# A change to a kernel

A Trainium2 kernel in Tile for eight cores. Each change is traced through the code before it is run; then its result is given, and at the end why.

## The reference

~~~python
import numpy as np
import jax
import jax.numpy as jnp
def _softmax(x, axis=-1):
    return jax.nn.softmax(x, axis=axis)
def _gelu(x):
    return jax.nn.gelu(x, approximate=True)
def _silu(x):
    return jax.nn.silu(x)
def _sigmoid(x):
    return jax.nn.sigmoid(x)
def _layernorm(x, axis=-1, eps=1e-05):
    m = jnp.mean(x, axis=axis, keepdims=True)
    v = jnp.var(x, axis=axis, keepdims=True)
    return (x - m) / jnp.sqrt(v + eps)
def _scatter_add(tgt, idx, src, axis=0):
    return tgt.at[idx].add(src)
def _segment_sum(src, seg, n):
    return jax.ops.segment_sum(src, seg, n)
kernel_name = 'mk_vit_tower_d1_tok_img2048_r4_a6f3b7'
def setup_float32(seed: int=0):
    np.random.seed(seed)
    _w = jnp.asarray
    def _rec_inputs():
        import jax
        import jax.numpy as jnp
        _rk = jax.random.key(0)
        x = -0.00286756 + 0.998052 * jax.random.normal(jax.random.fold_in(_rk, 1), (16, 192, 64, 2), jnp.float32)
        return x
    x = _rec_inputs()
    def _L0_tok_setup():
        import jax, jax.numpy as jnp
        import numpy as np
        H = 192
        N = 64
        CH = 1
        NSSM = 192
        L_VAL = 512
        key = jax.random.key(0)
        k_dt, k_C = jax.random.split(key, 2)
        log_dt = np.log(0.001) + jax.random.uniform(k_dt, (H,), dtype=jnp.float32) * (np.log(0.1) - np.log(0.001))
        B_ri = jnp.concatenate([jnp.ones((NSSM, N, 1), jnp.float32), jnp.zeros((NSSM, N, 1), jnp.float32)], axis=-1)
        inv_A_real = jnp.full((NSSM, N), np.log(0.5), dtype=jnp.float32)
        A_imag = jnp.tile(np.pi * jnp.arange(N, dtype=jnp.float32)[None, :], (NSSM, 1))
        C_ri = jax.random.normal(k_C, (CH, H, N, 2), dtype=jnp.float32)
        return {'log_dt': log_dt, 'B_ri': B_ri, 'inv_A_real': inv_A_real, 'A_imag': A_imag, 'C_ri': C_ri, 'L': L_VAL}
    _L0_tok_all = _L0_tok_setup()
    _L0_tok_in = {k: v for k, v in _L0_tok_all.items() if k in ('log_dt', 'B_ri', 'inv_A_real', 'A_imag')}
    del _L0_tok_all
    def _L0_attn_setup():
        import jax, jax.numpy as jnp
        import numpy as np
        B, S, HID = (1, 1024, 512)
        NH, NKV, D = (16, 4, 128)
        QPG = NH // NKV
        GROUP = (QPG + 2) * D
        TOTAL = NKV * GROUP
        key = jax.random.key(0)
        k0, k1, k2 = jax.random.split(key, 3)
        x = jax.random.normal(k0, (B, S, HID), dtype=jnp.float32)
        weight_qkv = jax.random.normal(k1, (TOTAL, HID), dtype=jnp.float32) * 0.02
        weight_proj = jax.random.normal(k2, (HID, NH * D), dtype=jnp.float32) * 0.02
        return {'x': x, 'weight_qkv': weight_qkv, 'weight_proj': weight_proj}
    _L0_attn_all = _L0_attn_setup()
    _L0_attn_in = {k: v for k, v in _L0_attn_all.items() if k in ('weight_qkv', 'weight_proj')}
    del _L0_attn_all
    def _L0_ffn_setup():
        import jax, jax.numpy as jnp
        import numpy as np
        TOP_K = 8
        key = jax.random.key(0)
        k1, k2, k3 = jax.random.split(key, 3)
        B, S, H, E = (4, 1024, 512, 64)
        hidden_states = jax.random.normal(k1, (B, S, H), dtype=jnp.float32)
        router_weight = jax.random.normal(k2, (E, H), dtype=jnp.float32)
        router_bias = jnp.zeros((E,), dtype=jnp.float32)
        expert_bias = jax.random.normal(k3, (E, H), dtype=jnp.float32) * 0.1
        return {'hidden_states': hidden_states, 'router_weight': router_weight, 'router_bias': router_bias, 'expert_bias': expert_bias}
    _L0_ffn_all = _L0_ffn_setup()
    _L0_ffn_in = {k: v for k, v in _L0_ffn_all.items() if k in ('router_weight', 'router_bias', 'expert_bias')}
    del _L0_ffn_all
    return {'x': x, 'L0_tok_log_dt': _L0_tok_in['log_dt'], 'L0_tok_B_ri': _L0_tok_in['B_ri'], 'L0_tok_inv_A_real': _L0_tok_in['inv_A_real'], 'L0_tok_A_imag': _L0_tok_in['A_imag'], 'L0_attn_weight_qkv': _L0_attn_in['weight_qkv'], 'L0_attn_weight_proj': _L0_attn_in['weight_proj'], 'L0_ffn_router_weight': _L0_ffn_in['router_weight'], 'L0_ffn_router_bias': _L0_ffn_in['router_bias'], 'L0_ffn_expert_bias': _L0_ffn_in['expert_bias']}
def reference_float32(x, L0_tok_log_dt, L0_tok_B_ri, L0_tok_inv_A_real, L0_tok_A_imag, L0_attn_weight_qkv, L0_attn_weight_proj, L0_ffn_router_weight, L0_ffn_router_bias, L0_ffn_expert_bias):
    import jax
    import jax.numpy as jnp
    def _L0_tok_ref(log_dt, B_ri, inv_A_real, A_imag, C_ri, L):
        import jax, jax.numpy as jnp
        import numpy as np
        H = 192
        N = 64
        CH = 1
        NSSM = 192
        L_VAL = 512
        dt = jnp.exp(log_dt)
        A = -jnp.exp(inv_A_real) + 1j * A_imag
        rep = H // A.shape[0]
        A = jnp.tile(A, (rep, 1))
        B = B_ri[..., 0] + 1j * B_ri[..., 1]
        B = jnp.tile(B, (rep, 1))[None]
        C = C_ri[..., 0] + 1j * C_ri[..., 1]
        C = (B[:, None, :, :] * C).reshape(-1, H, N)
        dtA = A * dt[:, None]
        C = C * (jnp.exp(dtA) - 1.0) / A
        ell = jnp.arange(L, dtype=jnp.float32)
        V = jnp.exp(dtA[:, :, None] * ell)
        K = 2.0 * jnp.einsum('chn,hnl->chl', C, V).real
        return K.astype(jnp.float32)
    def _L0_attn_ref(x, weight_qkv, weight_proj):
        import jax, jax.numpy as jnp
        import numpy as np
        B, S, HID = (1, 1024, 512)
        NH, NKV, D = (16, 4, 128)
        QPG = NH // NKV
        GROUP = (QPG + 2) * D
        TOTAL = NKV * GROUP
        b, s, _ = x.shape
        qkv = jnp.einsum('bsh,ph->bsp', x, weight_qkv).reshape(b, s, NKV, GROUP)
        q = qkv[..., :QPG * D].reshape(b, s, NKV, QPG, D)
        k = qkv[..., QPG * D:(QPG + 1) * D]
        v = qkv[..., (QPG + 1) * D:]
        scale = 1.0 / jnp.sqrt(jnp.float32(D))
        scores = jnp.einsum('bsgqd,btgd->bgqst', q, k) * scale
        causal = jnp.tril(jnp.ones((s, s), dtype=bool))
        scores = jnp.where(causal, scores, jnp.finfo(scores.dtype).min)
        attn = jax.nn.softmax(scores, axis=-1)
        out = jnp.einsum('bgqst,btgd->bsgqd', attn, v)
        out = out.reshape(b, s, NH * D)
        return jnp.einsum('bse,he->bsh', out, weight_proj)
    def _L0_ffn_ref(hidden_states, router_weight, router_bias, expert_bias):
        import jax, jax.numpy as jnp
        import numpy as np
        TOP_K = 8
        B, S, H = hidden_states.shape
        flat = hidden_states.reshape(B * S, H)
        logits = jnp.einsum('th,eh->te', flat, router_weight) + router_bias
        scores = jax.nn.softmax(logits, axis=-1)
        topk_w, topk_idx = jax.lax.top_k(scores, TOP_K)
        gathered_bias = expert_bias[topk_idx]
        out = flat * jnp.sum(topk_w, axis=-1, keepdims=True) + jnp.einsum('tk,tkh->th', topk_w, gathered_bias)
        return out.reshape(B, S, H)
    h = _L0_tok_ref(L0_tok_log_dt, L0_tok_B_ri, L0_tok_inv_A_real, L0_tok_A_imag, x, 512)
    h = h + _L0_attn_ref(_layernorm(h, axis=-1), L0_attn_weight_qkv, L0_attn_weight_proj)
    h = h + _L0_ffn_ref(_layernorm(h, axis=-1), L0_ffn_router_weight, L0_ffn_router_bias, L0_ffn_expert_bias)
    return h
_drawn_inputs = setup_float32
def setup_float32(seed=0):
    import zlib
    import numpy as np
    out = dict(_drawn_inputs(seed))
    spreads = {'L0_tok_inv_A_real': (-0.6931471824645996, 0.2), 'L0_ffn_router_bias': (0.0, 2.0)}
    factors = {}
    for name, (base, spread) in spreads.items():
        noise = np.random.default_rng([zlib.crc32(name.encode()), seed]).standard_normal(out[name].shape)
        drawn = base * np.exp(spread * noise) if base else spread * noise
        out[name] = jnp.asarray(drawn.astype(out[name].dtype))
    for name, factor in factors.items():
        out[name] = (out[name] * factor).astype(out[name].dtype)
    return out
def setup_inputs():
    return {k: jnp.asarray(v).astype(jnp.bfloat16) for k, v in setup_float32(0).items()}
def reference(**inputs):
    out = reference_float32(**{k: v.astype(jnp.float32) for k, v in inputs.items()})
    return jax.tree.map(lambda v: v.astype(jnp.bfloat16), out)
~~~

## The kernel

This version passes the check below.

~~~python
import math
from contextlib import ExitStack
import ml_dtypes
import numpy as np
from concourse import mybir
from concourse.kernels.custom_comms.mesh import tile_mesh_alltoall_device, tile_mesh_allgather_device
F32 = mybir.dt.float32
I32 = mybir.dt.int32
I16 = mybir.dt.int16
BF16 = mybir.dt.bfloat16
ACT = mybir.ActivationFunctionType
ALU = mybir.AluOpType
AX = mybir.AxisListType
NCORE = 8
B, H, N, L = 16, 192, 64, 512
HL = H // NCORE
CB = B // NCORE
TOK = CB * H
NA = L // 128
NH, NKV, D = 16, 4, 128
E_ = 64
GROUPS = [list(range(8))]
TWO_PI = 2.0 * math.pi
SIN_SCALE = TWO_PI * (1.0 - 1e-6) / 65536.0
NEG = -1.0e30
EPS = 1e-5
def input_shard_spec():
    ax = ("core_a", "core_b", "hbm")
    return {
        "x": (None, ax, None, None),
        "L0_tok_log_dt": (ax,),
        "L0_tok_B_ri": (ax, None, None),
        "L0_tok_inv_A_real": (ax, None),
        "L0_tok_A_imag": (ax, None),
        "L0_attn_weight_qkv": (ax, None),
        "L0_attn_weight_proj": (None, ax),
    }
NW = HL * 128
NG = 2 * HL * NA
B1, B0 = 8, 16
HM = 16
NM = HM * (B1 + B0)
ND = (HL - HM) * 128
KF, KR = 100, 56
MAGIC = 12582912.0
MAGIC_TURN = MAGIC * 65536.0
def _tables():
    bf = ml_dtypes.bfloat16
    df = np.zeros((KF, NW + NG), np.float32)
    dr = np.zeros((KR, NM + NG + ND), np.float32)
    for h in range(HL):
        for piece in range(3):
            row = 32 * piece + h
            df[row, h * 128 : (h + 1) * 128] = np.arange(128) - 64
            for g in range(2):
                o = g * HL * NA + h * NA
                df[row, NW + o : NW + o + NA] = 128.0 * np.arange(NA) + 64
        for piece in range(2):
            row = 32 * piece + h
            if h < HM:
                dr[row, h * B1 : (h + 1) * B1] = B0 * np.arange(B1)
                o = HM * B1 + h * B0
                dr[row, o : o + B0] = np.arange(B0)
            else:
                o = NM + NG + (h - HM) * 128
                dr[row, o : o + 128] = np.arange(128)
            for g in range(2):
                o = g * HL * NA + h * NA
                dr[row, NM + o : NM + o + NA] = 128.0 * np.arange(NA)
    df[96, :NW] = 1.0
    df[97, NW : NW + HL * NA] = 1.0
    df[98, NW + HL * NA :] = 1.0
    df[99, :NW] = 1.0
    off = np.zeros((128, 128), np.float32)
    q = 16384.0
    off[96, :64] = q
    off[97, :64], off[97, 64:] = q, 2 * q
    off[98, :64], off[98, 64:] = 2 * q, -q
    off[99] = MAGIC
    ident = np.eye(128, dtype=np.float32)
    i = np.arange(128)
    mask0 = np.where(i[None, :] <= i[:, None], 0.0, NEG)
    mask1 = np.where(np.arange(64)[None, :] <= (i % 64)[:, None], 0.0, NEG)
    consts = np.concatenate([ident, off, mask0, mask1], axis=1)
    return df.astype(bf), dr.astype(bf), consts.astype(bf)
def kernel(tc, ins, outs):
    nc = tc.nc
    out = outs[0]
    df_np, dr_np, consts_np = _tables()
    df_d = nc.inline_tensor(df_np)
    dr_d = nc.inline_tensor(dr_np)
    consts_d = nc.inline_tensor(consts_np)
    x, log_dt, B_ri = ins["x"], ins["L0_tok_log_dt"], ins["L0_tok_B_ri"]
    invA, A_im = ins["L0_tok_inv_A_real"], ins["L0_tok_A_imag"]
    wqkv, wproj = ins["L0_attn_weight_qkv"], ins["L0_attn_weight_proj"]
    wr, rb, eb = ins["L0_ffn_router_weight"], ins["L0_ffn_router_bias"], ins["L0_ffn_expert_bias"]
    V, G, A, T = nc.vector, nc.gpsimd, nc.scalar, nc.tensor
    with ExitStack() as st:
        const = st.enter_context(tc.tile_pool(name="const", bufs=1))
        big = st.enter_context(tc.tile_pool(name="big", bufs=1))
        psum = st.enter_context(tc.psum_pool(name="psum", bufs=1))
        ssm_cm = tc.tile_pool(name="ssm", bufs=1)
        ssm = ssm_cm.__enter__()
        def ps(shape, dt, tag, name):
            return psum.tile(shape, dt, tag=tag, bufs=2, name=name)
        par = ssm.tile([HL, 4, 2, N], BF16, name="par")
        ldt_b = ssm.tile([HL, 1], BF16, name="ldt_b")
        bri = ssm.tile([HL, N, 2], BF16, name="bri")
        cst = const.tile([128, 448], BF16, name="cst")
        df = ssm.tile([KF, NW + NG], BF16, name="df")
        dr = ssm.tile([KR, NM + NG + ND], BF16, name="dr")
        xin = ssm.tile([128, 3, N, 2], BF16, name="xin")
        wq_nat = ssm.tile([128, 3, 512], BF16, name="wq_nat")
        wp_nat = const.tile([128, 4, 256], BF16, name="wp_nat")
        wr_nat = const.tile([E_, 512], BF16, name="wr_nat")
        rb_t = const.tile([1, E_], BF16, name="rb_t")
        eb_t = const.tile([E_, 512], BF16, name="eb_t")
        nc.sync.dma_start(out=par[:, 0], in_=A_im[:, :].unsqueeze(1).broadcast_to([HL, 2, N]))
        A.dma_start(out=ldt_b[:], in_=log_dt[:].unsqueeze(1))
        nc.sync.dma_start(out=par[:, 1], in_=invA[:, :].unsqueeze(1).broadcast_to([HL, 2, N]))
        A.dma_start(out=cst[:], in_=consts_d[:, :])
        nc.sync.dma_start(out=dr[:], in_=dr_d[:, :])
        A.dma_start(out=bri[:], in_=B_ri[:, :, :])
        nc.sync.dma_start(out=wq_nat[:], in_=wqkv[:, :].rearrange("(j p) f -> p j f", p=128))
        nc.sync.dma_start(out=df[:], in_=df_d[:, :])
        nc.sync.dma_start(
            out=xin[:].rearrange("p j n r -> p j (n r)"),
            in_=x[:, :, :, :].rearrange("c h n r -> (c h) (n r)").rearrange("(j p) f -> p j f", p=128),
        )
        nc.sync.dma_start(out=wp_nat[:], in_=wproj[:, :].rearrange("(m p) e -> p m e", p=128))
        nc.sync.dma_start(out=wr_nat[:], in_=wr[:, :])
        nc.sync.dma_start(out=rb_t[:], in_=rb[:].unsqueeze(0))
        nc.sync.dma_start(out=eb_t[:], in_=eb[:, :])
        ident = cst[:, 0:128]
        mask0 = cst[:, 256:384]
        mask1 = cst[:, 384:448]
        epst = const.tile([128, 1], F32, name="epst")
        G.memset(epst[:], EPS)
        lr = ssm.tile([KR, 128], BF16, name="lr")
        G.memset(lr[:], 0.0)
        onesd = const.tile([128, 128], BF16, name="onesd")
        G.memset(onesd[:], 1.0 / L)
        ones = const.tile([1, 128], BF16, name="ones")
        G.memset(ones[:], 1.0)
        pb = []
        for i in range(2):
            t = const.tile([128, 4, CB, 64], BF16, name=f"pb{i}")
            G.memset(t[:], 0.0)
            pb.append(t)
        order = tc.manual_schedule(
            engines={mybir.EngineType.PE, mybir.EngineType.DVE, mybir.EngineType.Activation}
        )
        order.__enter__()
        warm = ssm.tile([1, 1], F32, name="warm")
        A.activation(warm[:], epst[0:1], ACT.Exp)
        P2 = [HL, 2 * N]
        dt = ssm.tile([HL, 1], F32, name="dt")
        A.activation(dt[:], ldt_b[:], ACT.Exp)
        eA = ssm.tile(P2, F32, name="eA")
        A.activation(eA[:], par[:, 1].rearrange("h d n -> h (d n)"), ACT.Exp)
        ldx = ssm.tile(P2, BF16, name="ldx")
        V.tensor_copy(ldx[:], ldt_b[:].broadcast_to(P2))
        lf = ssm.tile([128, 128], BF16, name="lf")
        V.tensor_copy(lf[:], cst[:, 128:256])
        f, fr, re = (ssm.tile(P2, F32, name=n) for n in ("f", "fr", "re"))
        V.tensor_scalar(re[:], eA[:], dt[:], -1.0, op0=ALU.mult, op1=ALU.mult)
        V.tensor_scalar(f[:], par[:, 0].rearrange("h d n -> h (d n)"), dt[:], 65536.0 / TWO_PI, op0=ALU.mult, op1=ALU.mult)
        rrem = ssm.tile(P2, F32, name="rrem")
        G.tensor_copy(lr[0:HL], re[:])
        G.tensor_tensor(rrem[:], re[:], lr[0:HL], op=ALU.subtract)
        G.tensor_copy(lr[32 : 32 + HL], rrem[:])
        V.tensor_scalar(fr[:], f[:], MAGIC_TURN, MAGIC_TURN, op0=ALU.add, op1=ALU.subtract)
        V.tensor_tensor(fr[:], f[:], fr[:], op=ALU.subtract)
        rem = fr
        for piece in range(3):
            view = lf[32 * piece : 32 * piece + HL, :]
            V.tensor_copy(view, rem[:])
            if piece < 2:
                nxt = ssm.tile(P2, F32, name=f"rem{piece}")
                V.tensor_tensor(nxt[:], rem[:], view, op=ALU.subtract)
                rem = nxt
        for r in range(2):
            G.tensor_copy(par[:, 2 + r], bri[:, :, r].unsqueeze(1).broadcast_to([HL, 2, N]))
        prT = ps([128, 5, HL], BF16, "o", "prT")
        T.transpose(prT[:, 4], ldx[:], ident[:HL, :HL])
        for j in (1, 0, 2, 3):
            T.transpose(prT[:, j], par[:, j].rearrange("h d n -> h (d n)"), ident[:HL, :HL])
        def small(name, k=1, dtp=F32):
            return ssm.tile([128, k, HL] if k > 1 else [128, HL], dtp, name=name)
        dtT, eAT, pT = small("dtT"), small("eAT"), small("pT", 3)
        A.activation(dtT[:], prT[:, 4], ACT.Exp)
        A.activation(eAT[:], prT[:, 1], ACT.Exp)
        V.tensor_copy(pT[:, 0], prT[:, 0])
        V.tensor_copy(pT[:, 1:3], prT[:, 2:4])
        aimT, bT = pT[:, 0], pT[:, 1:3]
        yi = small("yi", 2, I32)
        reT = small("reT")
        V.tensor_tensor(reT[:], eAT[:], dtT[:], op=ALU.mult)
        V.scalar_tensor_tensor(yi[:, 0], aimT, 65536.0 / TWO_PI, dtT[:], op0=ALU.mult, op1=ALU.mult)
        V.scalar_tensor_tensor(yi[:, 1], aimT, 32768.0 / TWO_PI, dtT[:], op0=ALU.mult, op1=ALU.mult)
        th = small("th")
        A.activation(th[:], reT[:], ACT.Tanh, scale=-0.5)
        den, a2 = small("den"), small("a2")
        G.tensor_tensor(den[:], eAT[:], eAT[:], op=ALU.mult)
        G.tensor_tensor(a2[:], aimT, aimT, op=ALU.mult)
        G.tensor_tensor(den[:], den[:], a2[:], op=ALU.add)
        mm = ssm.tile([128, NM], F32, name="mm")
        gmag = ssm.tile([128, NG], F32, name="gmag")
        mag = ssm.tile([128, HL, B1, B0], BF16, name="mag")
        magf = mag[:].rearrange("p h b c -> p (h b c)")
        for o, n, dst in (
            (0, NM, mm[:]),
            (NM, NG, gmag[:]),
            (NM + NG, 512, magf[:, HM * 128 : HM * 128 + 512]),
            (NM + NG + 512, 512, magf[:, HM * 128 + 512 :]),
        ):
            pr = ps([128, 512], F32, "q", "pr")
            T.matmul(pr[:, :n], lr[:], dr[:, o : o + n], start=True, stop=True)
            A.activation(dst, pr[:, :n], ACT.Exp)
        m1 = mm[:, 0 : HM * B1].rearrange("p (h b) -> p h b", h=HM)
        m0 = mm[:, HM * B1 :].rearrange("p (h b) -> p h b", h=HM)
        for i in range(4):
            hs = slice(4 * i, 4 * i + 4)
            G.tensor_tensor(
                mag[:, hs],
                m1[:, hs].unsqueeze(3).broadcast_to([128, 4, B1, B0]),
                m0[:, hs].unsqueeze(2).broadcast_to([128, 4, B1, B0]),
                op=ALU.mult,
            )
        def low16(ap):
            return ap.bitcast(I16)[..., ::2]
        sn = ssm.tile([128, NW], BF16, name="sn")
        wst = ssm.tile([128, NW], BF16, name="wst")
        def phase(o, n):
            pf = ps([128, 512], F32, "s", "pf")
            T.matmul(pf[:, :n], lf[0:KF, :], df[:, o : o + n], start=True, stop=True)
            return pf
        def sine(i):
            pf = phase(i * 512, 512)
            A.activation(sn[:, i * 512 : (i + 1) * 512], low16(pf[:]), ACT.Sin, scale=SIN_SCALE)
        def weight(i):
            s = slice(i * 512, (i + 1) * 512)
            V.tensor_tensor(wst[:, s], magf[:, s], sn[:, s], op=ALU.mult)
        pfg = phase(NW, NG)
        ti = ssm.tile([128, NG], I32, name="ti")
        V.tensor_copy(ti[:], pfg[:, :NG])
        A.preload_act_table(ACT.Sin)
        syh = small("syh", 2)
        A.activation(
            syh[:].rearrange("p k h -> p (k h)"),
            low16(yi[:].rearrange("p k h -> p (k h)")),
            ACT.Sin,
            scale=SIN_SCALE,
        )
        gsin = ssm.tile([128, NG], F32, name="gsin")
        A.activation(gsin[:], low16(ti[:]), ACT.Sin, scale=SIN_SCALE)
        sine(0)
        wq_mine = ssm.tile([128, NA, 384], BF16, name="wq_mine")
        for half in range(2):
            tp = ps([128, 2, 512], BF16, "t", "tp")
            for k in range(2):
                for j in range(3):
                    a = half * 2 + k
                    T.transpose(tp[:, k, j * 128 : (j + 1) * 128], wq_nat[:, j, a * 128 : (a + 1) * 128], ident)
            V.tensor_copy(wq_mine[:, half * 2 : half * 2 + 2], tp[:, :, 0:384])
        wqT = big.tile([128, NCORE, NA, 384], BF16, name="wqT")
        tile_mesh_allgather_device(
            tc,
            wqT[:].rearrange("p r a e -> p r (a e)"),
            wq_mine[:].rearrange("p a e -> p (a e)"),
            "R p f -> S p R f",
            replica_groups=GROUPS,
        )
        sine(1)
        cT = []
        for r in range(2):
            ct = ps([128, 3, 128], BF16, "o", "ct")
            for j in range(3):
                dup = ssm.tile([128, 2, N], BF16, tag="dup", bufs=3, name="dup")
                G.tensor_copy(dup[:], xin[:, j, :, r].unsqueeze(1).broadcast_to([128, 2, N]))
                T.transpose(ct[:, j, :], dup[:].rearrange("p d n -> p (d n)"), ident)
            cs = ssm.tile([128, B, HL], BF16, name=f"cs{r}")
            A.copy(cs[:].rearrange("p c h -> p (c h)"), ct[:].rearrange("p j q -> p (j q)"))
            cT.append(cs)
        for i in range(2, 6):
            sine(i)
        A.preload_act_table_set("natural_log_exp_and_others")
        p, s2, t0 = small("p"), small("s2"), small("t0")
        sy, sh = syh[:, 0], syh[:, 1]
        V.tensor_scalar(p[:], th[:], 1.0, None, op0=ALU.add)
        V.scalar_tensor_tensor(den[:], th[:], 1.0, den[:], op0=ALU.subtract, op1=ALU.mult)
        V.reciprocal(den[:], den[:])
        def b2(ap):
            return ap.unsqueeze(1).broadcast_to([128, 2, HL])
        e1 = small("e1", 2)
        ma, mb, pp, bb, qq = small("ma", 2), small("mb", 2), small("pp", 2), small("bb", 2), small("qq", 2)
        V.scalar_tensor_tensor(bb[:], bT, 2.0, b2(den[:]), op0=ALU.mult, op1=ALU.mult)
        V.scalar_tensor_tensor(s2[:], sh, 2.0, sh, op0=ALU.mult, op1=ALU.mult)
        V.tensor_tensor(e1[:, 1], p[:], sy, op=ALU.mult)
        V.tensor_tensor(t0[:], s2[:], p[:], op=ALU.mult)
        gs = ssm.tile([128, 2, HL, NA], F32, name="gs")
        V.tensor_tensor(gs[:].rearrange("p g h a -> p (g h a)"), gmag[:], gsin[:], op=ALU.mult)
        V.scalar_tensor_tensor(e1[:, 0], th[:], 2.0, t0[:], op0=ALU.mult, op1=ALU.subtract)
        V.tensor_tensor(ma[:], e1[:], b2(eAT[:]), op=ALU.mult)
        V.tensor_tensor(mb[:], e1[:], b2(aimT), op=ALU.mult)
        V.tensor_tensor(pp[:, 0], ma[:, 0], mb[:, 1], op=ALU.subtract)
        V.tensor_tensor(pp[:, 1], mb[:, 0], ma[:, 1], op=ALU.add)
        V.tensor_tensor(ma[:], pp[:], b2(bb[:, 0]), op=ALU.mult)
        V.tensor_tensor(mb[:], pp[:], b2(bb[:, 1]), op=ALU.mult)
        V.tensor_tensor(qq[:, 0], ma[:, 0], mb[:, 1], op=ALU.subtract)
        V.tensor_tensor(qq[:, 1], mb[:, 0], ma[:, 1], op=ALU.add)
        xr = ssm.tile([128, 2, HL, NA], F32, name="xr")
        xi = ssm.tile([128, 2, HL, NA], F32, name="xi")
        g12 = ssm.tile([128, 2, HL, NA], F32, name="g12")
        for dst, k in ((xr, 0), (xi, 1)):
            V.tensor_tensor(
                dst[:],
                gs[:],
                qq[:, k].unsqueeze(1).unsqueeze(3).broadcast_to([128, 2, HL, NA]),
                op=ALU.mult,
            )
        V.tensor_tensor(g12[:, 0], xr[:, 0], xi[:, 1], op=ALU.add)
        V.tensor_tensor(g12[:, 1], xr[:, 1], xi[:, 0], op=ALU.subtract)
        u = ssm.tile([128, 2, HL, NA, B], BF16, name="u")
        def outer(eng, hg, r):
            hs = slice(hg * 8, hg * 8 + 8)
            cv = cT[r][:, :, hs].rearrange("p c h -> p h c").unsqueeze(2).broadcast_to([128, 8, NA, B])
            gv = g12[:, r, hs].unsqueeze(3).broadcast_to([128, 8, NA, B])
            eng.tensor_tensor(u[:, r, hs], cv, gv, op=ALU.mult)
        snd_h = big.tile([128, B, NA, HL], BF16, name="snd_h")
        snd_x = big.tile([128, B, NA, HL], BF16, name="snd_x")
        sq = ssm.tile([128, 3, B, NA, 8], BF16, name="sq")
        def ssm_heads(hg):
            kp = ps([128, 8, NA, B], F32, "o", "kp")
            for h8 in range(8):
                h = hg * 8 + h8
                for r in range(2):
                    T.matmul(
                        kp[:, h8].rearrange("p a c -> p (a c)"),
                        wst[:, h * 128 : (h + 1) * 128],
                        u[:, r, h].rearrange("p a c -> p (a c)"),
                        start=r == 0,
                        stop=r == 1,
                    )
            hv = snd_h[:, :, :, hg * 8 : hg * 8 + 8]
            A.copy(hv.rearrange("p c a h -> p a c h"), kp[:].rearrange("p h a c -> p a c h"))
            V.tensor_tensor(sq[:, hg], hv, hv, op=ALU.mult)
            return hv
        def norm_stats(hg, hv):
            stt = ps([128, 2, B, 8], F32, "q", "stt")
            for k, src in enumerate((hv, sq[:, hg])):
                for a in range(NA):
                    T.matmul(stt[:, k], onesd[:], src[:, :, a], start=a == 0, stop=a == NA - 1)
            m2, mub, var, rstd = (
                ssm.tile([128, B, 8], d, tag=n, bufs=2, name=n) for n, d in (("m2", F32), ("mub", BF16), ("var", F32), ("rstd", BF16))
            )
            A.activation(m2[:], stt[:, 0], ACT.Square)
            V.tensor_copy(mub[:], stt[:, 0])
            V.tensor_tensor(var[:], stt[:, 1], m2[:], op=ALU.subtract)
            A.activation(var[:], var[:], ACT.Ln, bias=epst[:])
            A.activation(rstd[:], var[:], ACT.Exp, scale=-0.5)
            xv = snd_x[:, :, :, hg * 8 : hg * 8 + 8]
            V.tensor_tensor(xv, hv, mub[:].unsqueeze(2).broadcast_to([128, B, NA, 8]), op=ALU.subtract)
            return xv, rstd
        def normalise(xv, rstd):
            V.tensor_tensor(xv, xv, rstd[:].unsqueeze(2).broadcast_to([128, B, NA, 8]), op=ALU.mult)
        weight(0)
        outer(V, 0, 0)
        outer(G, 0, 1)
        weight(1)
        outer(G, 2, 0)
        outer(V, 1, 0)
        outer(V, 1, 1)
        weight(2)
        weight(3)
        h0 = ssm_heads(0)
        outer(V, 2, 1)
        h1 = ssm_heads(1)
        weight(4)
        weight(5)
        n0 = norm_stats(0, h0)
        h2 = ssm_heads(2)
        normalise(*n0)
        n1 = norm_stats(1, h1)
        normalise(*n1)
        n2 = norm_stats(2, h2)
        normalise(*n2)
        rx = big.tile([128, NCORE, CB, NA, HL], BF16, name="rx")
        rh = big.tile([128, NCORE, CB, NA, HL], BF16, name="rh")
        for src, dst in ((snd_x, rx), (snd_h, rh)):
            tile_mesh_alltoall_device(
                tc,
                dst[:].rearrange("p s c a h -> p s (c a h)"),
                src[:].rearrange("p (s c) a h -> p s (c a h)", c=CB),
                replica_groups=GROUPS,
            )
        wp_mine = big.tile([128, 2, 576], BF16, name="wp_mine")
        tp = ps([128, 2, 512], BF16, "t", "tp2")
        for k in range(2):
            for m in range(4):
                T.transpose(tp[:, k, m * 128 : (m + 1) * 128], wp_nat[:, m, k * 128 : (k + 1) * 128], ident)
        V.tensor_copy(wp_mine[:, :, 0:512], tp[:])
        wsum = const.tile([E_, 1], F32, name="wsum")
        V.tensor_reduce(wsum[:], wr_nat[:], axis=AX.X, op=ALU.add)
        wrc = const.tile([E_, 512], BF16, name="wrc")
        V.tensor_scalar(wsum[:], wsum[:], -1.0 / L, None, op0=ALU.mult)
        V.tensor_scalar(wrc[:], wr_nat[:], wsum[:], None, op0=ALU.add)
        wrT = const.tile([128, NA, E_], BF16, name="wrT")
        tp = ps([128, NA, E_], BF16, "t", "tp3")
        for a in range(NA):
            T.transpose(tp[:, a, :], wrc[:, a * 128 : (a + 1) * 128], ident[:E_, :E_])
        V.tensor_copy(wrT[:], tp[:])
        rp = ps([128, 2, E_], F32, "o", "rp")
        for k in range(2):
            for m in range(4):
                T.matmul(rp[:, k], wp_nat[:, m, k * 128 : (k + 1) * 128], wrT[:, m], start=m == 0, stop=m == 3)
        A.copy(wp_mine[:, :, 512:576], rp[:])
        rbp = ps([128, E_], F32, "o", "rbp")
        T.matmul(rbp[:], ones[:], rb_t[:], start=True, stop=True)
        rbb = const.tile([128, E_], F32, name="rbb")
        A.copy(rbb[:], rbp[:])
        wpT = big.tile([128, NCORE, 2, 576], BF16, name="wpT")
        tile_mesh_allgather_device(
            tc,
            wpT[:].rearrange("p r k e -> p r (k e)"),
            wp_mine[:].rearrange("p k e -> p (k e)"),
            "R p f -> S p R f",
            replica_groups=GROUPS,
        )
        order.__exit__(None, None, None)
        ssm_cm.__exit__(None, None, None)
        sb = st.enter_context(tc.tile_pool(name="sb", bufs=2, reuse_waits="tile"))
        xT = big.tile([128, NA, TOK], BF16, name="xT")
        hT = big.tile([128, NA, TOK], BF16, name="hT")
        for dst, src in ((xT, rx), (hT, rh)):
            for o, n, c, r, h in ((0, 192, 0, 0, 0), (256, 120, 1, 0, 0), (376, 8, 1, 5, 0), (192, 16, 1, 5, 8), (208, 48, 1, 6, 0)):
                if n < HL:
                    G.tensor_copy(dst[:, :, o : o + n], src[:, r, c, :, h : h + n])
                else:
                    G.tensor_copy(
                        dst[:, :, o : o + n].rearrange("p a (r h) -> p a r h", h=HL),
                        src[:, r : r + n // HL, c].rearrange("p r a h -> p a r h"),
                    )
        scale = 1.0 / math.sqrt(D)
        oT = big.tile([128, NH, TOK], BF16, name="oT")
        vs = []
        def project_v():
            for t in range(3):
                vp = ps([128, NKV, D], F32, "q", "vp")
                for a in range(NA):
                    T.matmul(vp[:], xT[:, a, t * 128 : (t + 1) * 128], wqT[:, 1::2, a, 256:384], start=a == 0, stop=a == NA - 1)
                vt = const.tile([128, NKV, D], BF16, name=f"v{t}")
                A.copy(vt[:], vp[:])
                vs.append(vt)
        def project_qk(g):
            q0 = sb.tile([128, 4, CB, 128], BF16, tag="q0", name="q0")
            q1 = sb.tile([128, CB, 4, 64], BF16, tag="q1", name="q1")
            kt = sb.tile([128, TOK], BF16, tag="kt", name="kt")
            def proj(i):
                blk = g * 6 + i
                pp = ps([128, TOK], F32, "q", "qkp")
                for a in range(NA):
                    T.matmul(
                        pp[:].rearrange("p (c r h) -> p c r h", c=CB, r=NCORE),
                        wqT[:, blk // 3, a, (blk % 3) * 128 : (blk % 3 + 1) * 128],
                        rx[:, :, :, a].rearrange("p r c h -> p c r h"),
                        start=a == 0,
                        stop=a == NA - 1,
                    )
                v = pp[:].rearrange("p (c s) -> p c s", c=CB)
                return v[:, :, 0:128], v[:, :, 128:192]
            lo, hi = proj(4)
            A.copy(kt[:].rearrange("p (k s) -> p k s", k=3)[:, 0:3:2], lo)
            A.copy(kt[:, 128:256].rearrange("p (c s) -> p c s", c=CB), hi)
            for i in range(4):
                lo, hi = proj(i)
                V.tensor_scalar(q0[:, i], lo, scale, None, op0=ALU.mult)
                A.mul(q1[:, :, i], hi, scale)
            return q0, q1, kt
        def softmax(g, c, qk, p1):
            q0, q1, kt = qk
            kc = kt[:, c * 192 : c * 192 + 192]
            ko, mo = (0, 128) if c == 0 else (64, 0)
            s0 = ps([128, 4, 128], F32, "s", "s0")
            T.matmul(s0[:], ident, mask0.unsqueeze(1).broadcast_to([128, 4, 128]), start=True, stop=False)
            for i in range(4):
                T.matmul(s0[:, i], q0[:, i, c], kc[:, ko : ko + 128], start=False, stop=i == 3)
            s1_ = ps([128, 2, 192], F32, "s", "s1_")
            T.matmul(
                s1_[:, :, mo : mo + 64], ident, mask1.unsqueeze(1).broadcast_to([128, 2, 64]),
                start=True, stop=False, skip_group_check=True,
            )
            for i in range(2):
                T.matmul(
                    s1_[:, i], q1[:, c, 2 * i : 2 * i + 2].rearrange("p i s -> p (i s)"), kc,
                    start=False, stop=i == 1, skip_group_check=True,
                )
            nm = sb.tile([128, 6], F32, tag="nm", bufs=3, name="nm")
            V.tensor_reduce(nm[:, 0:4], s0[:], axis=AX.X, op=ALU.max, negate=True)
            V.tensor_reduce(nm[:, 4:6], s1_[:], axis=AX.X, op=ALU.max, negate=True)
            ss = sb.tile([128, 6], F32, tag="ss", bufs=3, name="ss")
            p0 = sb.tile([128, 4, 128], BF16, tag="p0", bufs=3, name="p0")
            for i in range(4):
                A.activation(p0[:, i], s0[:, i], ACT.Exp, bias=nm[:, i : i + 1], accum_out=ss[:, i : i + 1])
            for i in range(2):
                A.activation(p1[:, i, c], s1_[:, i], ACT.Exp, bias=nm[:, 4 + i : 5 + i], accum_out=ss[:, 4 + i : 5 + i])
            rs = sb.tile([128, 6], F32, tag="rs6", bufs=3, name="rs6")
            V.reciprocal(rs[:], ss[:])
            for i in range(4):
                if i < 2:
                    V.tensor_scalar(p0[:, i], p0[:, i], rs[:, i : i + 1], None, op0=ALU.mult)
                else:
                    G.tensor_scalar(p0[:, i], p0[:, i], rs[:, i : i + 1], 1.0, op0=ALU.mult, op1=ALU.mult)
            V.tensor_scalar(p1[:, 0, c], p1[:, 0, c], rs[:, 4:5], None, op0=ALU.mult)
            G.tensor_scalar(p1[:, 1, c], p1[:, 1, c], rs[:, 5:6], 1.0, op0=ALU.mult, op1=ALU.mult)
            return p0
        def attend(g, p0s, p1):
            pbg = pb[g % 2]
            p1f = p1[:].rearrange("p i c t -> p i (c t)")
            ptss = []
            for c in range(CB):
                pt = ps([128, 1024], BF16, "t", "pt")
                for i in range(4):
                    T.transpose(pt[:, i * 128 : (i + 1) * 128], p0s[c][:, i], ident)
                ko = 0 if c == 0 else 256
                for i in range(2):
                    T.transpose(pt[:, 512 + i * 128 : 640 + i * 128], p1f[:, i, ko : ko + 128], ident)
                if c == 1:
                    for i in range(2):
                        T.transpose(pt[:, 768 + i * 128 : 896 + i * 128], p1f[:, i, 128:256], ident)
                pts = sb.tile([128, 768], BF16, tag="pts", bufs=3, name="pts")
                V.tensor_copy(pts[:], pt[:, 0:768])
                ptss.append(pts)
                if c == 1:
                    pt2 = pt[:, 768:1024].rearrange("p (i s) -> p i s", i=4)
                    V.tensor_copy(pbg[0:64, :, 0], pt2[0:64])
                    A.copy(pbg[64:128, :, 1], pt2[64:128])
            og = oT[:, 4 * g : 4 * g + 4]
            for c in range(CB):
                op = ps([128, 4, 128], F32, "o", "op")
                T.matmul(op[:].rearrange("p i s -> p (i s)"), vs[2 * c][:, g], ptss[c][:, 0:512], start=True, stop=True)
                (V.tensor_copy if c else A.copy)(og[:, :, 256 * c : 256 * c + 128], op[:])
            op = ps([128, 4, CB, 64], F32, "o", "op1")
            T.matmul(op[:], vs[1][:, g], pbg[:], start=True, stop=False)
            for c in range(CB):
                T.matmul(
                    op[:, :, c], vs[2 * c][:, g], ptss[c][:, 512:768].rearrange("p (i s) -> p i s", i=4),
                    start=False, stop=c == 1,
                )
            V.tensor_copy(og[:, :, 128:256], op[:].rearrange("p i c s -> p i (c s)"))
        qk = project_qk(0)
        for g in range(NKV):
            p1 = sb.tile([128, 2, CB, 192], BF16, tag="p1", name="p1")
            p0s = [softmax(g, c, qk, p1) for c in range(CB)]
            if g == 0:
                project_v()
            if g + 1 < NKV:
                qk = project_qk(g + 1)
            attend(g, p0s, p1)
        every_all = big.tile([128, 3, NCORE, 512], BF16, name="every_all")
        for t in range(3):
            ts = slice(t * 128, (t + 1) * 128)
            acc = ps([128, 512], F32, "q", "acc")
            lg = ps([128, E_], F32, "s", "lg")
            for a in range(NA):
                T.matmul(lg[:], hT[:, a, ts], wrT[:, a], start=a == 0, stop=False)
                T.matmul(acc[:, a * 128 : (a + 1) * 128], hT[:, a, ts], ident, start=a == 0, stop=False)
            for k in range(NH):
                T.matmul(acc[:], oT[:, k, ts], wpT[:, k // 2, k % 2, 0:512], start=False, stop=k == NH - 1)
                T.matmul(lg[:], oT[:, k, ts], wpT[:, k // 2, k % 2, 512:576], start=False, stop=k == NH - 1)
            w = lambda shape, name, dtp=F32: sb.tile(shape, dtp, tag=name, name=name)
            st6, mv, rs = w([128, 6], "st6"), w([128, 2], "mv"), w([128, 1], "rs")
            V.bn_stats(st6[:], acc[:])
            V.bn_aggr(mv[:], st6[:])
            A.activation(rs[:], mv[:, 1:2], ACT.Ln, bias=epst[:])
            A.activation(rs[:], rs[:], ACT.Exp, scale=-0.5)
            lo, t8 = w([128, E_], "lo"), w([128, 8], "t8")
            V.scalar_tensor_tensor(lo[:], lg[:], rs[:], rbb[:], op0=ALU.mult, op1=ALU.add)
            V.max(t8[:], lo[:])
            nmx, e, z, e8, sk = w([128, 1], "nmx"), w([128, E_], "e"), w([128, 1], "z"), w([128, 8], "e8"), w([128, 1], "sk")
            V.tensor_scalar(nmx[:], t8[:, 0:1], -1.0, None, op0=ALU.mult)
            A.activation(e[:], lo[:], ACT.Exp, bias=nmx[:], accum_out=z[:])
            A.activation(e8[:], t8[:], ACT.Exp, bias=nmx[:], accum_out=sk[:])
            mr = w([128, E_], "mr")
            V.match_replace(mr[:], t8[:], lo[:], -3.0e38)
            wt = w([128, E_], "wt", BF16)
            V.scalar_tensor_tensor(wt[:], mr[:], -2.9e38, e[:], op0=ALU.is_lt, op1=ALU.mult)
            wp_ = ps([E_, 128], BF16, "t", "wp_")
            T.transpose(wp_[:], wt[:], ident)
            wT = w([E_, 128], "wT", BF16)
            V.tensor_copy(wT[:], wp_[:])
            pe = ps([128, 512], F32, "o", "pe")
            T.matmul(pe[:], wT[:], eb_t[:], start=True, stop=True)
            rz, rsS, al, be = w([128, 1], "rz"), w([128, 1], "rsS"), w([128, 1], "al"), w([128, 1], "be")
            V.reciprocal(rz[:], z[:])
            V.scalar_tensor_tensor(rsS[:], sk[:], rz[:], rs[:], op0=ALU.mult, op1=ALU.mult)
            V.tensor_scalar(al[:], rsS[:], 1.0, None, op0=ALU.add)
            V.scalar_tensor_tensor(be[:], rsS[:], -1.0, mv[:, 0:1], op0=ALU.mult, op1=ALU.mult)
            base = w([128, 512], "base")
            A.activation(base[:], acc[:], ACT.Identity, bias=be[:], scale=al[:])
            mine = sb.tile([128, 512], BF16, tag="mine", bufs=3, name="mine")
            V.scalar_tensor_tensor(mine[:], pe[:], rz[:], base[:], op0=ALU.mult, op1=ALU.add)
            every = every_all[:, t]
            tile_mesh_allgather_device(tc, every, mine[:], "R p f -> S p R f", replica_groups=GROUPS)
            ov = out[:, :, :].rearrange("(r c) h l -> c h r l", c=CB)
            if t == 0:
                nc.sync.dma_start(out=ov[0, 0:128], in_=every)
            elif t == 2:
                nc.sync.dma_start(out=ov[1, 0:128], in_=every)
            else:
                nc.sync.dma_start(out=ov[0, 128:192], in_=every[0:64])
                A.dma_start(out=ov[1, 128:192], in_=every[64:128])
~~~

## The check

Each version is built for the chip and then run in the instruction-level simulator with its race detector on. The run must end, and the outputs must be finite and agree with the reference within bounds. A version can fail by a data race, a semaphore race, a deadlock, NaN or inf, wrong values, a read of memory that it has not written, or a refusal by the build. The simulator fills memory that was never written with NaN and refuses most reads of bytes that still belong to an earlier tile. Tile gives a tile its slot at its first write; tiles of one tag take their slots in the order in which the code first writes them, while other ready work may be reordered; a deadlock over slots is found when the kernel is built. The race detector takes semaphore waits and drains, with what follows from them, as order. Queue order serves between TensorE's matmuls and transposes, except in the row-tile case below; on another engine it does not order a compute instruction's write after an earlier compute instruction's read, whatever the distance. It also counts as data races, when nothing orders them, two engines on one PSUM bank and 32-partition quadrant, reads included; two matmuls from different row tiles of one tiling mode into one bank and quadrant; and two Pool instructions in which different Q7 cores both read or both write the same 16 partitions, the cores being counted from each operand's start partition. A wait on an engine's compute instruction covers its earlier compute instructions. Most reads of SBUF or PSUM bytes last written under another tensor's name are refused, padding included.

## Change 1, to the kernel above

~~~diff
--- before.py
+++ after.py
@@ -51,10 +51,10 @@
     for h in range(HL):
         for piece in range(3):
             row = 32 * piece + h
-            df[row, h * 128 : (h + 1) * 128] = np.arange(128) - 64
+            df[row, NG + h * 128 : NG + (h + 1) * 128] = np.arange(128) - 64
             for g in range(2):
                 o = g * HL * NA + h * NA
-                df[row, NW + o : NW + o + NA] = 128.0 * np.arange(NA) + 64
+                df[row, o : o + NA] = 128.0 * np.arange(NA) + 64
         for piece in range(2):
             row = 32 * piece + h
             if h < HM:
@@ -67,21 +67,23 @@
             for g in range(2):
                 o = g * HL * NA + h * NA
                 dr[row, NM + o : NM + o + NA] = 128.0 * np.arange(NA)
-    df[96, :NW] = 1.0
-    df[97, NW : NW + HL * NA] = 1.0
-    df[98, NW + HL * NA :] = 1.0
-    df[99, :NW] = 1.0
+    df[96, NG:] = 1.0
+    df[97, : HL * NA] = 1.0
+    df[98, HL * NA : NG] = 1.0
+    df[99, NG:] = 1.0
     off = np.zeros((128, 128), np.float32)
     q = 16384.0
-    off[96, :64] = q
-    off[97, :64], off[97, 64:] = q, 2 * q
-    off[98, :64], off[98, 64:] = 2 * q, -q
+    off[96, 0::2] = q
+    off[97, 0::2], off[97, 1::2] = q, -q
+    off[98, :] = 2 * q
     off[99] = MAGIC
+    swap = np.zeros((128, 128), np.float32)
+    swap[np.arange(128), np.arange(128) ^ 1] = 1.0
     ident = np.eye(128, dtype=np.float32)
     i = np.arange(128)
     mask0 = np.where(i[None, :] <= i[:, None], 0.0, NEG)
     mask1 = np.where(np.arange(64)[None, :] <= (i % 64)[:, None], 0.0, NEG)
-    consts = np.concatenate([ident, off, mask0, mask1], axis=1)
+    consts = np.concatenate([ident, off, swap, mask0, mask1], axis=1)
     return df.astype(bf), dr.astype(bf), consts.astype(bf)
 def kernel(tc, ins, outs):
     nc = tc.nc
@@ -103,37 +105,41 @@
         ssm = ssm_cm.__enter__()
         def ps(shape, dt, tag, name):
             return psum.tile(shape, dt, tag=tag, bufs=2, name=name)
-        par = ssm.tile([HL, 4, 2, N], BF16, name="par")
+        aim_b = ssm.tile([HL, N], BF16, name="aim_b")
+        inv_b = ssm.tile([HL, N], BF16, name="inv_b")
         ldt_b = ssm.tile([HL, 1], BF16, name="ldt_b")
         bri = ssm.tile([HL, N, 2], BF16, name="bri")
-        cst = const.tile([128, 448], BF16, name="cst")
+        cst = const.tile([128, 576], BF16, name="cst")
         df = ssm.tile([KF, NW + NG], BF16, name="df")
         dr = ssm.tile([KR, NM + NG + ND], BF16, name="dr")
-        xin = ssm.tile([128, 3, N, 2], BF16, name="xin")
+        xin = ssm.tile([128, 3, N * 2], BF16, name="xin")
         wq_nat = ssm.tile([128, 3, 512], BF16, name="wq_nat")
         wp_nat = const.tile([128, 4, 256], BF16, name="wp_nat")
         wr_nat = const.tile([E_, 512], BF16, name="wr_nat")
         rb_t = const.tile([1, E_], BF16, name="rb_t")
         eb_t = const.tile([E_, 512], BF16, name="eb_t")
-        nc.sync.dma_start(out=par[:, 0], in_=A_im[:, :].unsqueeze(1).broadcast_to([HL, 2, N]))
+        nc.sync.dma_start(out=inv_b[:], in_=invA[:, :])
         A.dma_start(out=ldt_b[:], in_=log_dt[:].unsqueeze(1))
-        nc.sync.dma_start(out=par[:, 1], in_=invA[:, :].unsqueeze(1).broadcast_to([HL, 2, N]))
-        A.dma_start(out=cst[:], in_=consts_d[:, :])
+        nc.sync.dma_start(out=aim_b[:], in_=A_im[:, :])
+        A.dma_start(out=cst[:, 0:256], in_=consts_d[:, 0:256])
         nc.sync.dma_start(out=dr[:], in_=dr_d[:, :])
         A.dma_start(out=bri[:], in_=B_ri[:, :, :])
+        nc.sync.dma_start(out=df[:, 0:1216], in_=df_d[:, 0:1216])
         nc.sync.dma_start(out=wq_nat[:], in_=wqkv[:, :].rearrange("(j p) f -> p j f", p=128))
-        nc.sync.dma_start(out=df[:], in_=df_d[:, :])
         nc.sync.dma_start(
-            out=xin[:].rearrange("p j n r -> p j (n r)"),
+            out=xin[:],
             in_=x[:, :, :, :].rearrange("c h n r -> (c h) (n r)").rearrange("(j p) f -> p j f", p=128),
         )
+        nc.sync.dma_start(out=df[:, 1216:], in_=df_d[:, 1216:])
+        nc.sync.dma_start(out=cst[:, 256:], in_=consts_d[:, 256:])
         nc.sync.dma_start(out=wp_nat[:], in_=wproj[:, :].rearrange("(m p) e -> p m e", p=128))
         nc.sync.dma_start(out=wr_nat[:], in_=wr[:, :])
         nc.sync.dma_start(out=rb_t[:], in_=rb[:].unsqueeze(0))
         nc.sync.dma_start(out=eb_t[:], in_=eb[:, :])
         ident = cst[:, 0:128]
-        mask0 = cst[:, 256:384]
-        mask1 = cst[:, 384:448]
+        swap = cst[:, 256:384]
+        mask0 = cst[:, 384:512]
+        mask1 = cst[:, 512:576]
         epst = const.tile([128, 1], F32, name="epst")
         G.memset(epst[:], EPS)
         lr = ssm.tile([KR, 128], BF16, name="lr")
@@ -142,56 +148,57 @@
         G.memset(onesd[:], 1.0 / L)
         ones = const.tile([1, 128], BF16, name="ones")
         G.memset(ones[:], 1.0)
-        pb = []
-        for i in range(2):
-            t = const.tile([128, 4, CB, 64], BF16, name=f"pb{i}")
-            G.memset(t[:], 0.0)
-            pb.append(t)
         order = tc.manual_schedule(
-            engines={mybir.EngineType.PE, mybir.EngineType.DVE, mybir.EngineType.Activation}
+            engines={mybir.EngineType.PE, mybir.EngineType.DVE, mybir.EngineType.Activation, mybir.EngineType.Pool}
         )
         order.__enter__()
         warm = ssm.tile([1, 1], F32, name="warm")
         A.activation(warm[:], epst[0:1], ACT.Exp)
-        P2 = [HL, 2 * N]
+        P2 = [HL, N, 2]
+        def flat(t):
+            return t.rearrange("h n r -> h (n r)")
+        def two(ap):
+            return ap.unsqueeze(2).broadcast_to(P2)
         dt = ssm.tile([HL, 1], F32, name="dt")
         A.activation(dt[:], ldt_b[:], ACT.Exp)
         eA = ssm.tile(P2, F32, name="eA")
-        A.activation(eA[:], par[:, 1].rearrange("h d n -> h (d n)"), ACT.Exp)
-        ldx = ssm.tile(P2, BF16, name="ldx")
-        V.tensor_copy(ldx[:], ldt_b[:].broadcast_to(P2))
+        A.activation(eA[:], two(inv_b[:]), ACT.Exp)
+        par = ssm.tile([HL, 5, N, 2], BF16, name="par")
+        V.tensor_copy(par[:, 0], ldt_b[:].unsqueeze(2).broadcast_to(P2))
+        V.tensor_copy(par[:, 1], two(inv_b[:]))
+        V.tensor_copy(par[:, 2, :, 0], aim_b[:])
+        V.tensor_scalar(par[:, 2, :, 1], aim_b[:], -1.0, None, op0=ALU.mult)
         lf = ssm.tile([128, 128], BF16, name="lf")
         V.tensor_copy(lf[:], cst[:, 128:256])
         f, fr, re = (ssm.tile(P2, F32, name=n) for n in ("f", "fr", "re"))
         V.tensor_scalar(re[:], eA[:], dt[:], -1.0, op0=ALU.mult, op1=ALU.mult)
-        V.tensor_scalar(f[:], par[:, 0].rearrange("h d n -> h (d n)"), dt[:], 65536.0 / TWO_PI, op0=ALU.mult, op1=ALU.mult)
+        V.tensor_scalar(f[:], two(aim_b[:]), dt[:], 65536.0 / TWO_PI, op0=ALU.mult, op1=ALU.mult)
         rrem = ssm.tile(P2, F32, name="rrem")
-        G.tensor_copy(lr[0:HL], re[:])
-        G.tensor_tensor(rrem[:], re[:], lr[0:HL], op=ALU.subtract)
-        G.tensor_copy(lr[32 : 32 + HL], rrem[:])
+        G.tensor_copy(lr[0:HL], flat(re[:]))
+        G.tensor_tensor(flat(rrem[:]), flat(re[:]), lr[0:HL], op=ALU.subtract)
+        G.tensor_copy(lr[32 : 32 + HL], flat(rrem[:]))
+        G.tensor_copy(par[:, 3], two(bri[:, :, 0]))
+        G.tensor_copy(par[:, 4, :, 0], bri[:, :, 1])
+        G.tensor_scalar(par[:, 4, :, 1], bri[:, :, 1], -1.0, 1.0, op0=ALU.mult, op1=ALU.mult)
         V.tensor_scalar(fr[:], f[:], MAGIC_TURN, MAGIC_TURN, op0=ALU.add, op1=ALU.subtract)
         V.tensor_tensor(fr[:], f[:], fr[:], op=ALU.subtract)
         rem = fr
         for piece in range(3):
             view = lf[32 * piece : 32 * piece + HL, :]
-            V.tensor_copy(view, rem[:])
+            V.tensor_copy(view, flat(rem[:]))
             if piece < 2:
                 nxt = ssm.tile(P2, F32, name=f"rem{piece}")
-                V.tensor_tensor(nxt[:], rem[:], view, op=ALU.subtract)
+                V.tensor_tensor(flat(nxt[:]), flat(rem[:]), view, op=ALU.subtract)
                 rem = nxt
-        for r in range(2):
-            G.tensor_copy(par[:, 2 + r], bri[:, :, r].unsqueeze(1).broadcast_to([HL, 2, N]))
         prT = ps([128, 5, HL], BF16, "o", "prT")
-        T.transpose(prT[:, 4], ldx[:], ident[:HL, :HL])
-        for j in (1, 0, 2, 3):
-            T.transpose(prT[:, j], par[:, j].rearrange("h d n -> h (d n)"), ident[:HL, :HL])
+        for j in range(5):
+            T.transpose(prT[:, j], flat(par[:, j]), ident[:HL, :HL])
         def small(name, k=1, dtp=F32):
             return ssm.tile([128, k, HL] if k > 1 else [128, HL], dtp, name=name)
         dtT, eAT, pT = small("dtT"), small("eAT"), small("pT", 3)
-        A.activation(dtT[:], prT[:, 4], ACT.Exp)
+        A.activation(dtT[:], prT[:, 0], ACT.Exp)
         A.activation(eAT[:], prT[:, 1], ACT.Exp)
-        V.tensor_copy(pT[:, 0], prT[:, 0])
-        V.tensor_copy(pT[:, 1:3], prT[:, 2:4])
+        V.tensor_copy(pT[:], prT[:, 2:5])
         aimT, bT = pT[:, 0], pT[:, 1:3]
         yi = small("yi", 2, I32)
         reT = small("reT")
@@ -236,12 +243,12 @@
             T.matmul(pf[:, :n], lf[0:KF, :], df[:, o : o + n], start=True, stop=True)
             return pf
         def sine(i):
-            pf = phase(i * 512, 512)
+            pf = phase(NG + i * 512, 512)
             A.activation(sn[:, i * 512 : (i + 1) * 512], low16(pf[:]), ACT.Sin, scale=SIN_SCALE)
-        def weight(i):
+        def weight(eng, i):
             s = slice(i * 512, (i + 1) * 512)
-            V.tensor_tensor(wst[:, s], magf[:, s], sn[:, s], op=ALU.mult)
-        pfg = phase(NW, NG)
+            eng.tensor_tensor(wst[:, s], magf[:, s], sn[:, s], op=ALU.mult)
+        pfg = phase(0, NG)
         ti = ssm.tile([128, NG], I32, name="ti")
         V.tensor_copy(ti[:], pfg[:, :NG])
         A.preload_act_table(ACT.Sin)
@@ -272,18 +279,19 @@
             replica_groups=GROUPS,
         )
         sine(1)
-        cT = []
-        for r in range(2):
-            ct = ps([128, 3, 128], BF16, "o", "ct")
-            for j in range(3):
-                dup = ssm.tile([128, 2, N], BF16, tag="dup", bufs=3, name="dup")
-                G.tensor_copy(dup[:], xin[:, j, :, r].unsqueeze(1).broadcast_to([128, 2, N]))
-                T.transpose(ct[:, j, :], dup[:].rearrange("p d n -> p (d n)"), ident)
-            cs = ssm.tile([128, B, HL], BF16, name=f"cs{r}")
-            A.copy(cs[:].rearrange("p c h -> p (c h)"), ct[:].rearrange("p j q -> p (j q)"))
-            cT.append(cs)
+        cT = [ssm.tile([128, B, HL], BF16, name=f"cs{r}") for r in range(2)]
+        ct = ps([128, 3, 128], BF16, "o", "ct")
+        for j in range(3):
+            T.transpose(ct[:, j, :], xin[:, j], ident)
+        A.copy(cT[0][:].rearrange("p c h -> p (c h)"), ct[:].rearrange("p j q -> p (j q)"))
+        weight(G, 0)
+        weight(G, 1)
+        ct1 = ps([128, B, HL], F32, "o", "ct1")
+        T.matmul(ct1[:], swap, cT[0][:], start=True, stop=True)
         for i in range(2, 6):
             sine(i)
+            if i == 3:
+                A.copy(cT[1][:], ct1[:])
         A.preload_act_table_set("natural_log_exp_and_others")
         p, s2, t0 = small("p"), small("s2"), small("t0")
         sy, sh = syh[:, 0], syh[:, 1]
@@ -344,7 +352,10 @@
                     )
             hv = snd_h[:, :, :, hg * 8 : hg * 8 + 8]
             A.copy(hv.rearrange("p c a h -> p a c h"), kp[:].rearrange("p h a c -> p a c h"))
-            V.tensor_tensor(sq[:, hg], hv, hv, op=ALU.mult)
+            if hg < 2:
+                A.activation(sq[:, hg].rearrange("p c a h -> p a c h"), kp[:].rearrange("p h a c -> p a c h"), ACT.Square)
+            else:
+                V.tensor_tensor(sq[:, hg], hv, hv, op=ALU.mult)
             return hv
         def norm_stats(hg, hv):
             stt = ps([128, 2, B, 8], F32, "q", "stt")
@@ -364,27 +375,30 @@
             return xv, rstd
         def normalise(xv, rstd):
             V.tensor_tensor(xv, xv, rstd[:].unsqueeze(2).broadcast_to([128, B, NA, 8]), op=ALU.mult)
-        weight(0)
         outer(V, 0, 0)
         outer(G, 0, 1)
-        weight(1)
         outer(G, 2, 0)
+        weight(V, 2)
         outer(V, 1, 0)
         outer(V, 1, 1)
-        weight(2)
-        weight(3)
+        weight(V, 3)
         h0 = ssm_heads(0)
         outer(V, 2, 1)
+        weight(V, 4)
+        weight(V, 5)
         h1 = ssm_heads(1)
-        weight(4)
-        weight(5)
         n0 = norm_stats(0, h0)
+        normalise(*n0)
         h2 = ssm_heads(2)
-        normalise(*n0)
         n1 = norm_stats(1, h1)
         normalise(*n1)
         n2 = norm_stats(2, h2)
         normalise(*n2)
+        pb = []
+        for i in range(2):
+            t = const.tile([128, 4, CB, 64], BF16, name=f"pb{i}")
+            G.memset(t[:], 0.0)
+            pb.append(t)
         rx = big.tile([128, NCORE, CB, NA, HL], BF16, name="rx")
         rh = big.tile([128, NCORE, CB, NA, HL], BF16, name="rh")
         for src, dst in ((snd_x, rx), (snd_h, rh)):
~~~

### Trace

1. Hunks in order.
 - Tables: `df` puts the NG=192 coarse columns first and the weight columns at 192; `off` rows 96–98 become alternating; a `swap` block joins `consts` (576 columns).
 - Tiles and loads: `aim_b`, `inv_b` replace DMA-filled `par`; `cst` and `df` load in two parts each; `xin` becomes [128, 3, 128].
 - `pb` memsets move later; Pool joins `manual_schedule`.
 - Parameters: partition order becomes 2n+d instead of 64d+n; `par` has five rows; odd copies of A_imag and of B's imaginary part are negated.
 - `phase` offsets move; `weight` takes an engine.
 - `cT`: one transposed copy, then a matmul by `swap` into `ct1`, tag "o".
 - `ssm_heads`: `sq` for hg<2 comes from ACT Square of `kp`. The order of weights, heads and normalisations changes.

2. Table indices. For h=0 the weight columns are 192..319, for h=23 they are 3136..3263, and 192+3072=3264 is the width. Coarse columns: g=0 covers 0..95, g=1 covers 96..191. `df[97, : HL * NA]` marks 0..95 and `df[98, HL * NA : NG]` marks 96..191. `phase(0, NG)` reads 0..191; `phase(NG + i * 512, 512)` reads 192..703 for i=0, 1216..1727 for i=2, 2752..3263 for i=5. The first `df` DMA carries 0:1216, which is exactly the coarse block plus sines 0 and 1; the second carries the rest. Every column has a writer under the same tile name.

3. Constants. The widths are 128+128+128+128+64=576. `swap = cst[:, 256:384]`, `mask0` 384:512 and `mask1` 512:576 agree with the concatenation. The first DMA writes 0:256, the ident and `off` columns that `lf` and the early transposes use; the second writes 256:576. Values ±16384, 32768 and 12582912 are exact in bf16.

4. Do the parameter shapes fit? `ldt_b[:].unsqueeze(2).broadcast_to(P2)` runs [24,1] to [24,1,1] to [24,64,2]. `two(inv_b[:])` is [24,64,1] spread to 2. All five rows of `par` are written: 0 and 1 whole, 2 in both columns by VectorE; 3 whole and 4 in both columns by Pool. The transposes read `flat(par[:, j])`, 128 contiguous columns, after those writes. Each output `prT[:, j]` has 24 bf16 at a 48-byte step, so pairs are whole aligned words, as the Trainium skill's PSUM page requires of a 2-byte transpose. Row 0 goes to `dtT`, row 1 to `eAT`, rows 2:5 to `pT`, so `aimT` and `bT` hold A_imag and B as named.

5. Is the odd-partition algebra right, given that `f` uses unsigned `aim_b` while `aimT` is negated on odd partitions? Let G = q·V for the coarse step, with parts gr, gi. The wanted sum is cos·(cr·gr − ci·gi) − sin·(cr·gi + ci·gr). On even partitions nothing differs from before: cos weight, C real in `cT[0]`, `gs` = cos and −sin (rows 97 and 98 give q and 2q). Then `g12[:, 0]` = cos·qr − sin·qi = gr and `g12[:, 1]` = −sin·qr − cos·qi = −gi.

6. Odd partitions. `off[96]` is 0 there, so the weight is sin θ with θ positive, as `f` is unsigned. Row 97 gives −q: sin(θ − quarter turn) = −cos. Row 98 gives 2q: −sin. `aimT` and B's imaginary part are negated, `sy` flips sign and `s2` does not, so `qq` is the conjugate: qr, −qi. Then `g12[:, 0]` = −cos·qr + (−sin)(−qi) = −(cos·qr − sin·qi) = −gr. `g12[:, 1]` = xr[1] − xi[0] = −sin·qr − (−cos)(−qi) = −sin·qr − cos·qi = −gi.

7. What do the two `cT` hold on odd partitions? `xin[:, j]` columns are (n r), so the transpose puts C real of n on partition 2n and C imaginary on 2n+1. The symmetric `swap` exchanges neighbours: `cT[1]` has imaginary on even, real on odd. Odd sum: sin·(ci·(−gr) + cr·(−gi)), the required term. Even: cos·(cr·gr + ci·(−gi)). The signs agree, so the suspicion of step 5 turns out to be the design itself.

8. The `swap` matmul: bf16 0/1 weights with one nonzero per column give the values exactly in fp32, and the cast back to bf16 is exact. `ct1` takes 16·24·4=1536 bytes, within one 2 KiB bank. It is started with `start=True`, so old bits are cleared.

9. Tag "o", two slots: prT slot 0, ct slot 1, ct1 slot 0, kp0 slot 1, kp1 slot 0, kp2 slot 1. Can a fixed order lock? ct1 needs prT's readers, which lie earlier. ACT order is sine 1, copy of `ct`, sines 2 and 3, copy of `ct1`, sines 4 and 5. PE order is phase 1, the `ct` transposes, ct1, phases 2..5. ct1 waits for ACT's copy, which waits only on earlier PE work. Phase 4 needs phase 2's slot of tag "s", freed by sine 2. kp1 needs the `ct1` copy, issued before. Nothing points backwards.

10. Pool order now: `lr` pieces, `par` 3 and 4, `den`, `a2`, `mag`, then weights 0 and 1, outers (0,1) and (2,0), `pb`. Weight 0 reads `sn` 0:512 from `sine(0)` and `magf` heads 0–3 from Pool's first `mag` step; weight 1 reads `sine(1)` and the second step. Both sines are issued earlier, and ACT's sines 0 and 1 need no Pool result. What Pool instructions the collectives issue is in code not printed; program order alone gives no cycle in the printed lines.

11. Q7 cores: the added Pool operands (`par`, `bri`, `wst`, `magf`, `sn`) all start at partition 0, so a given 16 partitions keep one core. The lr[32:56] copy, with its offset start, differs only in its flattened view. None of the added Pool operands is in PSUM.

12. Head groups. `ssm_heads(0)` reads wst blocks 0 and 1 (Pool) and u heads 0–7 from outers (0,0), (0,1). `ssm_heads(1)` reads blocks 2, 3 and outers (1,0), (1,1). `ssm_heads(2)` reads blocks 4, 5 and outers (2,0), (2,1). All are issued before their readers. `normalise(*n0)` before `ssm_heads(2)` touches only group 0 columns.

13. `sq` from ACT: `sq[:, hg]` is [B, NA, 8], rearranged to a c h, matching `kp` rearranged the same way. Square of the fp32 sum instead of the bf16 one shifts the variance by rounding only. Both PSUM readers are on ACT; for hg=2 the VectorE path reads SBUF as before. ACT.Square was already used beside Ln and Exp.

14. `pb`: each tile is still zeroed before its first partial write in `attend`, so the untouched quarters are zero. Space shrinks in `ssm` by the three `dup` buffers and `ldx`, and `cst` grows 256 bytes: no concern.

15. Weighing. The indices, signs and slot orders all close. The riskiest new access is the odd-partition product of `cT[1]` with `g12[:, 1]`, closed by the `off[97, 1::2]` value −q together with the negated rows of `par`. What remains is Pool's place in the fixed order beside collectives that are not printed. The forecast is a pass.

Verdict before the run: it passes the check (chance of passing: 86 in 100).

### Result

The version passed the check.

## Why change 1 passed

A near version gave wrong values:

~~~text
AssertionError: relative error 9.935933e-01 > 2e-2
assert 0.9935932697036188 < 0.02
~~~

From that version to this one:

~~~diff
--- before.py
+++ after.py
@@ -69,5 +69,5 @@
                 dr[row, NM + o : NM + o + NA] = 128.0 * np.arange(NA)
     df[96, NG:] = 1.0
-    df[97, :NG] = 1.0
+    df[97, : HL * NA] = 1.0
     df[98, HL * NA : NG] = 1.0
     df[99, NG:] = 1.0
~~~

The easiest break is the coarse phase block. `phase(0, NG)` covers columns 0..191, and `gsin` must hold two different terms: half 0 (0..95) the cosine, negated on odd partitions, half 1 (96..191) minus the sine. The selector rows of `df` decide this through the matmul with `off`.

`df[97, : HL * NA]` stops at column 95 and `df[98, HL * NA : NG]` starts at 96, so each column gets one offset. In half 0, even partitions get q (+cos) and odd ones −q (−cos). In half 1, all get 2q (−sin). With these, `g12` becomes gr and −gi on even partitions, −gr and −gi on odd ones.

The near version's `df[97, :NG]` reaches half 1 too. There the offsets add: q + 2q = 3q on even partitions, giving −cos, and −q + 2q = q on odd ones, giving +cos. Half 1 of `gsin` is then minus half 0, up to rounding, and the coarse sine is lost. Nothing is unwritten or non-finite, so the fault appears only in the comparison: relative error 9.935933e-01 against 2e-2. The weight columns, from NG on, have row 97 zero in both versions.

The deciding rule is arithmetic in the code: one offset row per coarse column.

On a chip. No chip run of this version is shown, and a pass in the simulator leaves that open.

The trace in hindsight. The forecast was right. Step 2 decided it by marking row 97 on 0..95 and row 98 on 96..191; steps 5 and 6 turned those offsets into the signs of `gs` and `g12`, and the near run confirms that split matters.

Step 1 is false: "`off` rows 96–98 become alternating". Only rows 96 and 97 alternate; `off[98, :] = 2 * q` is 32768 on every partition, and step 6 used it that way.

Step 10 rested on unprinted collective code for Pool's fixed order; the pass settles that doubt for the build and the simulator. Its remark that "ACT's sines 0 and 1 need no Pool result" holds for their operands only: in ACT's fixed order they follow the Exp of `pr`, whose matmul reads Pool's `lr`, and the transposes ahead of them on TensorE read `par` rows 3 and 4. Those Pool instructions stand before the weights, so no cycle follows.

Step 14's space count is incomplete: the `dup` buffers and `ldx` free 1024 bytes per partition before padding, but the fifth row of `par` and the new `aim_b` and `inv_b` take back 512.

To carry over. Where one-hot selector rows add phase offsets through a matmul, check for every column block that exactly the intended row is set, and sum the offsets on even and odd partitions separately.
